# A change to a kernel

A Trainium2 kernel in raw Bass. Each change is traced through the code before it is run; then its result is given, and at the end why.

## The inputs

The reference program's inputs, by name, type and shape:

~~~text
L0_attn_x: float32 [2, 4096, 256]
L0_attn_norm_w: float32 [256]
L0_attn_in_proj_w: float32 [1024, 256]
L0_attn_conv_w: float32 [512, 1, 4]
L0_attn_conv_b: float32 [512]
L0_attn_x_proj_w: float32 [48, 512]
L0_attn_dt_proj_w: float32 [512, 16]
L0_attn_dt_proj_b: float32 [512]
L0_attn_A_log: float32 [512, 16]
L0_attn_D_param: float32 [512]
L0_attn_out_proj_w: float32 [256, 512]
L0_ffn_gate_w: float32 [8, 256]
L0_ffn_w1: float32 [8, 512, 256]
L0_ffn_w2: float32 [8, 256, 512]
L0_ffn_w3: float32 [8, 512, 256]
~~~

## The kernel

This version passes the check below. Parts that the changes do not touch are left out, as marked.

~~~python
from contextlib import ExitStack
import concourse.bass as bass
from concourse import mybir
F32 = mybir.dt.float32
ALU = mybir.AluOpType
ACT = mybir.ActivationFunctionType
AX = mybir.AxisListType
P = 128
LN_EPS = 1e-5
RMS_EPS = 1.1920928955078125e-07
JITTER2 = 0.02
def wait(eng, sem, value):
    if not isinstance(value, int) or value > 0:
        eng.wait_ge(sem, value)
def at_col(table, i):
    return table[:, i:i + 1] if isinstance(i, int) else table[:, bass.ds(i, 1)]
def build(nc, x, norm_w, inT_d, conv_w, conv_b, xpT_d, dtT_d, dt_b, A_log, D_par, outT_d, gwT_d, w1T_d, w2T_d, w3T_d, out):
    BATCH, SEQ, DM = x.shape
    DI = conv_w.shape[0]
    TAPS = conv_w.shape[2]
    NS = A_log.shape[1]
    R = dtT_d.shape[0]
    E = gwT_d.shape[1]
    HID = w1T_d.shape[2]
    T = 256
    NT = T // P
    KD = DM // P
    CH = DI // P
    IC = HID // P
    U = CH * NS // 2
    assert U == 32 and BATCH == 2 and NT == 2
    ROWS = R + 2 * NS
    BIAS_ROW = 64
    HALO = TAPS - 1
    JB = SEQ // T
    RING = 8
# ... lines 37 to 55 stand in the diff
        def sb(name, shape, dt=F32):
            return ctx.enter_context(nc.sbuf_tensor(name, shape, dt))
        def psum(name, shape, dt=F32):
            return ctx.enter_context(nc.psum_tensor(name, shape, dt))
        def sem(name):
            return ctx.enter_context(nc.semaphore(name))
        ROW = DM + 2
        part = TILES * ROW
        W = sb("W", [P, part + 8 * 1024])
        expert = KD * HID
        wt = W[:, 0:WSLOTS * 3 * expert].rearrange("p (r m) -> p r m", r=WSLOTS)
        w1 = wt[:, :, 0:expert].rearrange("p r (k i) -> p r k i", k=KD)
        w3 = wt[:, :, expert:2 * expert].rearrange("p r (k i) -> p r k i", k=KD)
# ... lines 69 to 76 stand in the diff
        xpT = sb("xpT", [P, CH, ROWS])
        dtT = sb("dtT", [BIAS_ROW + 1, DI])
        cb_row = dtT[BIAS_ROW:BIAS_ROW + 1, :]
        KDT = ROWS + 1
        gwT = sb("gwT", [P, KD, E])
        nw = sb("nw", [P, KD])
        cw = sb("cw", [P, CH, TAPS])
        dpar = sb("dpar", [P, CH])
# ... lines 85 to 87 left out
        ident = sb("ident", [P, P])
        mean = scratch[5][:, 512:576]
        vv, yy, aa = [scratch[5][:, at:at + 2 * TILES].rearrange("p (k t) -> p k t", k=2) for at in (576, 704, 832)]
        rstd = yy[:, 0, :]
# ... lines 92 to 95 left out
        nm = sb("nm", [P, TILES])
# ... lines 97 to 120 left out
        xtT = sb("xtT", [P, KD, P])
        ones = xtT[:, 0, :]
# ... lines 123 to 129 stand in the diff
        G = psum("G", [P, 2, HID])
# ... lines 131 to 151 stand in the diff
        lg = scratch[0][:, 0:TILES * E].rearrange("p (t e) -> p t e", e=E)
        lgabs = scratch[0][:, TILES * E:2 * TILES * E].rearrange("p (t e) -> p t e", e=E)
        bnst = scratch[2][:, 0:TILES * 6].rearrange("p (t k) -> p t k", k=6)
# ... lines 155 to 161 stand in the diff
        rows_v = out.rearrange("b (j r) d -> b j r d", r=T)
        out_v = out.rearrange("b (j t p) d -> b j p t d", p=P, t=NT)
        MOMENTS, FINISH, NEWTON = 8, 4, 4
# ... lines 165 to 171 stand in the diff
            for _ in range(k):
                j, b = (j, 0) if b else (j - 1, 1)
                if isinstance(j, int) and j < 0:
# ... lines 175 to 194 left out
        def tiles_at(j, b, v, stage):
            known = isinstance(j, int)
            for k in range(PER):
                at = k * 2 * U // PER + stage
                if at == U * b + v and not (known and (j < J0 or j == JB - 2 and k >= LAST or j == JB - 1)):
                    return (j - J0) * PER + k, k
# ... lines 201 to 230 stand in the diff
        block = ctx.enter_context(nc.Block())
        @block.sync
        def _(sp):
            def load_x(j, b):
                n = number(j, b)
                sp.wait_ge(s_inT, 16)
                if isinstance(n, int) and n < 3:
                    wait(sp, s_xn, 2 * n)
# ... lines 239 to 241 left out
            def reload_x(j, b):
                n = number(j, b)
                sp.wait_ge(s_inT, 16)
# ... lines 245 to 253 left out
            def load_b(j, b, r):
# ... lines 255 to 257 left out
                wait(sp, s_dbu, 32 * n + 4 * (r + 1 - BRING))
                sp.dma_start(bbc[:, r % BRING], b_dram[b][2 * r:2 * r + 2, :].partition_broadcast(P)).then_inc(s_b[r % BRING], 16)
            def store_out(j, b):
                sp.wait_ge(s_res, number(j, b) + 1)
                sp.dma_start(out_v[b, j], res).then_inc(s_mamba, 16)
            def first_weights(g):
                e = sp.value_load(at_col(eid[0:1, :], g), min_val=0, max_val=E - 1)
                for to, src in ((w1, w1T_d), (w3, w3T_d), (w2, w2T_d)):
                    sp.dma_start(to[:, g], src[bass.ds(e, 1)].rearrange("a (k p) i -> p (a k) i", p=P)).then_inc(s_w[g], 16)
            def load_weights(g, r, to, src, free):
                e = sp.value_load(at_col(eid[0:1, :], g), min_val=0, max_val=E - 1)
# ... lines 269 to 281 stand in the diff
                    sp.dma_start(x_all[:, n // 2, n % 2, :, 0:DM], x_v[n % 2, n // 2]).then_inc(s_xall[g], 16)
# ... lines 283 to 288 stand in the diff
            for g in range(3, len(XGROUPS)):
                load_all(g)
            load_x(0, 1)
# ... lines 292 to 311 stand in the diff
                for v in range(32):
                    if v % 4 == 0 and v // 4 + LEAD < 8:
# ... lines 314 to 321 stand in the diff
                        store_out(*prv)
                    if due("result", v - 2) and nxt and after(*nxt):
# ... lines 324 to 338 stand in the diff
            run(sp, step)
            reload_x(JB - 1, 1)
            store_out(JB - 1, 1)
            sp.wait_ge(s_bst, 16 * 2 * JB)
            sp.wait_ge(s_mamba, 16 * 2 * JB)
# ... lines 344 to 369 stand in the diff
                    pool.wait_ge(s_sc, 16 * NTILES)
                pool.wait_ge(s_mamba, 16 * (n + 1))
                pool.dma_start(rows_v[n % 2, n // 2], moe_dram[n * T:(n + 1) * T, :], accum_op=ALU.add,
                               max_dma_last_dim=4 * 4 * DM).then_inc(s_add, 16)
            def make_dbu(blk, v):
# ... lines 375 to 379 left out
                if q == 0:
                    wait(pool, s_htr, g - RING + 2)
                    wait(pool, s_carry, NS * n + s + 1 - RING // 2)
# ... lines 383 to 389 left out
            def w_minus_1(j, b):
                pool.tensor_scalar(tmpA[:, :, :], tmpB[:, :, :], 1.0, -1.0, ALU.add, ALU.add).then_inc(s_wm, 1)
            def correction(j, b):
                n = number(j, b)
                pool.wait_ge(s_wm, n + 1)
                pool.tensor_tensor(tmpA[:, :, :], tmpB[:, :, :], tmpA[:, :, :], ALU.subtract).then_inc(s_corr, 1)
            def make_delta(j, b):
# ... lines 397 to 399 left out
                pool.tensor_tensor(delta[:, b], delta[:, b], tmpA[:, :, :], ALU.add).then_inc(s_delta, 1)
# ... lines 401 to 404 left out
            pool.memset(ident[:, :], 0.0).then_inc(s_id, 1)
            pool.wait_ge(s_id, 1)
            pool.affine_select(out=ident[:, :], in_=ident[:, :], compare_op=ALU.not_equal, fill=1.0, base=0,
                               pattern=[[-1, P]], channel_multiplier=1).then_inc(s_id, 1)
            pool.memset(ones[:, :], 1.0).then_inc(s_id, 1)
            pool.wait_ge(s_id, 3)
# ... lines 411 to 417 stand in the diff
            pool.wait_ge(s_id, 6)
            pool.memset(one_row, 1.0).then_inc(s_id, 1)
            pool.wait_ge(s_id, 7)
            pool.memset(dtT[0:ROWS, :], 0.0).then_inc(s_id, 1)
# ... lines 422 to 431 stand in the diff
            w_minus_1(0, 0)
            correction(0, 0)
# ... lines 434 to 437 left out
            def step(j, b):
                nxt = after(j, b)
                for v in range(32):
                    if nxt and due("wm", v):
# ... lines 442 to 447 stand in the diff
                        make_dbu(nxt, v + AHEAD - 32)
                    if nxt:
# ... lines 450 to 452 left out
                            correction(*nxt)
                        if due("delta", v):
# ... lines 455 to 463 stand in the diff
                        add_result(i)
            run(pool, step)
            add_result(2 * JB - 1)
        @block.scalar
        def _(act):
            def dispatch_T(i):
# ... lines 470 to 475 stand in the diff
                act.activation(yy[:, :, lo:TILES], vv[:, :, lo:TILES], ACT.Ln).then_inc(s_rs0, 1)
            def first_rsqrt_exp():
                lo = EARLY * NT
                act.wait_ge(s_rs0, 1)
                act.activation(yy[:, :, lo:TILES], yy[:, :, lo:TILES], ACT.Exp, scale=-0.5).then_inc(s_rs0, 1)
# ... lines 481 to 488 stand in the diff
                    act.activation(xr[:, t, :], xraw[:, t, :], ACT.Identity, bias=at_col(nrs, q),
                                   scale=at_col(rs, q)).then_inc(s_xn, 1)
            def residual(j, b):
                n = number(j, b)
                act.wait_ge(s_xres, 16 * (n + 1))
                for t in range(NT):
                    q = NT * n + t
                    act.activation(xraw[:, t, :], xraw[:, t, :], ACT.Identity, bias=at_col(nm, q),
                                   scale=at_col(onep, q)).then_inc(s_oacc, 1)
            def evacuate_rT(j, b):
                n = number(j, b)
                act.wait_ge(s_tr, n + 1)
                wait(act, s_zmm, 2 * (n - 1))
                act.copy(xrT[:, b], FB[:, :, :]).then_inc(s_xT, 1)
            def logits():
                act.wait_ge(s_plg, TILES)
                act.copy(lg[:, :, :], LG).then_inc(s_lg, 1)
                act.activation(lgabs[:, :, :], LG, ACT.Abs).then_inc(s_lg, 1)
            def route_exp():
                act.wait_ge(s_nd, 1)
                act.activation(scratch[3], scratch[3], ACT.Exp, scale=-1.0).then_inc(s_rexp, 1)
            def tile_step(j, b, v):
                if at := tiles_at(j, b, v, XT_COPY):
                    g, k = at
# ... lines 513 to 523 stand in the diff
                    g, k = at
# ... lines 525 to 532 stand in the diff
                wait(act, s_sp, 2 * n)
                wait(act, s_halo, 2 * n)
# ... lines 535 to 540 left out
            def copy_xs(j, b, q):
                n = number(j, b)
                act.wait_ge(s_xsmm, 2 * n + q + 1)
                src = FA if q else FB
                act.copy(xs[:, 2 * q:2 * q + 2, HALO:HALO + T], src[:, :, :]).then_inc(s_xs, 1)
            def tanh_u(j, b, q):
                n = number(j, b)
                act.wait_ge(s_conv, 2 * n + q + 1)
                wait(act, s_z, 2 * (n - 1))
                act.activation(tmpB[:, 2 * q:2 * q + 2, :], (FA if q else FB)[:, :, :], ACT.Tanh,
                               scale=0.5).then_inc(s_tu, 1)
# ... lines 552 to 580 left out
            def tanh_z(j, b, q):
# ... lines 582 to 585 left out
                act.activation(tmpB[:, 2 * q:2 * q + 2, :], (FA if q else FB)[:, :, :], ACT.Tanh,
                               scale=0.5).then_inc(s_tz, 1)
            def make_da(blk, v):
# ... lines 589 to 592 left out
                wait(act, s_scan, 32 * n + v - 1)
# ... lines 594 to 601 left out
            def front(j, b):
# ... lines 603 to 609 left out
                copy_xdbc(j, b)
                abs_dt(j, b, 0)
# ... lines 612 to 629 stand in the diff
            act.activation(nega[:, :, :], alog[:, :, :], ACT.Exp).then_inc(s_nega, 1)
            front(0, 0)
            first_rsqrt()
            copy_cT(0, 0)
# ... lines 634 to 639 stand in the diff
                for v in range(32):
                    if v < 31:
# ... lines 642 to 644 left out
                    if v % 2 == 0:
# ... lines 646 to 651 stand in the diff
                        if v == LOGITS:
                            logits()
                        if v == ROUTE:
# ... lines 655 to 690 left out
        def _(dve):
# ... lines 692 to 715 left out
            def refine(lo, hi):
                to = slice(lo, hi)
                dve.wait_ge(s_rs0, 2)
# ... lines 719 to 722 left out
            def tables(lo, hi):
                to = slice(lo, hi)
                chain(dve.tensor_copy(rs[:, to], yy[:, 1, to]))
                chain(dve.scalar_tensor_tensor(out=nm[:, to], in0=mean[:, to], scalar=-1.0, in1=yy[:, 0, to],
                                               op0=ALU.mult, op1=ALU.mult))
# ... lines 728 to 737 stand in the diff
                done += 1
                ins.then_inc(s_route, 1)
                dve.wait_ge(s_route, done)
            def four(i):
                return scratch[i].rearrange("p (w t e) -> p w t e", w=2, e=E)
            def route():
# ... lines 744 to 747 left out
                diff, diffc, equal, keep, onehot, tmp = (four(i) for i in (2, 3, 4, 5, 6, 7))
                link(dve.memset(starts, 1.0))
                link(dve.memset(sv[:, :, 0:1], 0.0))
                dve.wait_ge(s_lg, 2)
# ... lines 752 to 758 left out
                dve.tensor_scalar(scratch[3], scratch[2], 0.0, None, ALU.max).then_inc(s_nd, 1)
# ... lines 760 to 771 left out
                link(dve.scalar_tensor_tensor(out=scratch[6][:, 512:1024], in0=count, scalar=1.0,
                                              in1=scratch[4][:, 512:1024], op0=ALU.is_equal, op1=ALU.mult))
                dve.wait_ge(s_rexp, 1)
                link(dve.tensor_tensor(scratch[7], scratch[3], scratch[5], ALU.mult))
                total = scratch[3][:, 0:2 * TILES]
                link(dve.tensor_reduce(total, scratch[7].rearrange("p (q e) -> p q e", e=E), AX.X, ALU.add))
# ... lines 778 to 784 stand in the diff
                for w in range(2):
                    link(dve.tensor_copy(bye[:, :, w, :], oh[:, w].rearrange("p t e -> p e t")))
                starts = scratch[7]
                link(dve.memset(starts, 1.0))
                link(dve.memset(starts.rearrange("p (e q) -> p e q", e=E)[:, :, 0:1], 0.0))
# ... lines 790 to 793 left out
                dve.wait_ge(s_route, done)
                dve.tensor_copy(small[:, 1, :], small[:, 0, :]).then_inc(s_tot, 1)
                dve.wait_ge(s_cnt, 1)
# ... lines 797 to 801 left out
                link(dve.tensor_tensor(small[:, 6, :], small[:, 5, :], small[:, 4, :], ALU.subtract))
                link(dve.scalar_tensor_tensor(out=small[:, 7, :], in0=small[:, 6, :], scalar=float(P),
                                              in1=small[:, 2, :], op0=ALU.mult, op1=ALU.add))
                add = small[:, 7, :].unsqueeze(2).to_broadcast([P, E, 2 * TILES])
                link(dve.tensor_tensor(rank_e, rank_e, add, ALU.add))
# ... lines 807 to 822 stand in the diff
                    dve.wait_ge(s_th, g + 1)
                    dve.scalar_tensor_tensor(out=ha[:, :], in0=ha[:, :], scalar=1.0, in1=G[:, 0, :],
                                             op0=ALU.add, op1=ALU.mult).then_inc(s_a2, 1)
            def tile_ha(j, b, v):
                if at := tiles_at(j, b, v, MULT):
                    g, k = at
                    dve.wait_ge(s_h3, g + 1)
                    dve.wait_ge(s_a2, g + 1)
                    dve.tensor_tensor(ha[:, :], ha[:, :], G[:, 1, :], ALU.mult).then_inc(s_ha, 1)
            def silu_u(j, b, q):
                n = number(j, b)
                dve.wait_ge(s_tu, 2 * n + q + 1)
                wait(dve, s_ymm, 2 * (n - 1))
                dve.scalar_tensor_tensor(out=u2[:, b, 2 * q:2 * q + 2, :], in0=tmpB[:, 2 * q:2 * q + 2, :], scalar=1.0,
                                         in1=(FA if q else FB)[:, :, :], op0=ALU.add, op1=ALU.mult).then_inc(s_u, 1)
            def relu_ln(j, b, q):
                n = number(j, b)
                dve.wait_ge(s_ln, n + 1)
                dve.scalar_tensor_tensor(out=delta[:, b, 2 * q:2 * q + 2, :], in0=(FA if q else FB)[:, :, :], scalar=0.0,
                                         in1=lnw[:, 2 * q:2 * q + 2, :], op0=ALU.max, op1=ALU.add).then_inc(s_sp, 1)
# ... lines 843 to 865 left out
            def silu_z(j, b, q):
                n = number(j, b)
                dve.wait_ge(s_tz, 2 * n + q + 1)
                wait(dve, s_omm, NT * n)
                dve.scalar_tensor_tensor(out=zs[:, 2 * q:2 * q + 2, :], in0=tmpB[:, 2 * q:2 * q + 2, :], scalar=1.0,
                                         in1=(FA if q else FB)[:, :, :], op0=ALU.add, op1=ALU.mult).then_inc(s_z, 1)
# ... lines 872 to 877 left out
            def result(j, b):
# ... lines 879 to 881 left out
                wait(dve, s_mamba, 16 * n)
                dve.tensor_tensor(res, FA[:, :, :], xraw[:, :, :], ALU.add).then_inc(s_res, 1)
            stats(0)
# ... lines 885 to 895 stand in the diff
                              ALU.mult).then_inc(s_prep, 1)
            for at, to, by in ((0, R, 0.5), (R, R + NS, 0.25), (R + NS, ROWS, 0.5)):
                dve.tensor_scalar(xpT[:, :, at:to], xpT[:, :, at:to], by, None, ALU.mult).then_inc(s_prep, 1)
            dve.wait_ge(s_nega, 1)
            dve.tensor_scalar(nega[:, :, :], nega[:, :, :], -1.0, None, ALU.mult).then_inc(s_prep, 1)
            dve.tensor_scalar(hdpar[:, :], dpar[:, :], 0.5, None, ALU.mult).then_inc(s_prep, 1)
            dve.wait_ge(s_prep, KD + 6)
            dve.tensor_tensor(dskip[:, :, :], ident[:, :].unsqueeze(1).to_broadcast([P, CH, P]),
                              hdpar[:, :].unsqueeze(2).to_broadcast([P, CH, P]), ALU.mult).then_inc(s_prep, 1)
            dve.wait_ge(s_outT, 16)
# ... lines 906 to 913 left out
            moments(EARLY * NT, TILES)
            for q in range(2):
# ... lines 916 to 923 stand in the diff
                for v in range(32):
                    scan(j, b, v)
                    if u := lagged(j, b, v, LAG):
# ... lines 927 to 937 stand in the diff
                        if q := due("gate_y", v, 2):
# ... lines 939 to 957 left out
        def _(pe):
# ... lines 959 to 984 left out
            def in_proj(b, q, half):
                dst = FA if q else FB
                for c in range(2):
                    at = half * DI + (2 * q + c) * P
# ... lines 989 to 1010 left out
            def conv(j, b, c):
# ... lines 1012 to 1015 left out
                dst = (FA if q else FB)[:, c % 2, :]
# ... lines 1017 to 1045 left out
            def transpose_h(blk, u):
# ... lines 1047 to 1051 left out
                wait(pe, s_acc, 32 * n + u - 1)
# ... lines 1053 to 1055 left out
            def y_mm(j, b, q):
# ... lines 1057 to 1059 left out
                dst = FA if q else FB
# ... lines 1061 to 1064 left out
                for m in range(2):
                    c = 2 * q + m
                    for k in range(NT):
                        i = pe.matmul(dst[:, m, k * P:(k + 1) * P], yT[:, b, k, c * P:(c + 1) * P], ident[:, :],
                                      start=False, stop=True, skip_group_check=True)
                i.then_inc(s_ymm, 1)
            def count_ranks():
                pe.wait_ge(s_tot, 1)
# ... lines 1073 to 1085 stand in the diff
                    pe.wait_ge(s_xtT, g + 1)
                    pe.wait_ge(s_w[k % WSLOTS], 48 * filled(j, b, v, H1))
                    wait(pe, s_yo, g)
# ... lines 1089 to 1092 left out
                    i.then_inc(s_h1, 1)
                if at := tiles_at(j, b, v, H3):
# ... lines 1095 to 1099 left out
                    i.then_inc(s_h3, 1)
                if at := tiles_at(j, b, v, Y):
                    g, k = at
                    pe.wait_ge(s_ha, g + 1)
# ... lines 1104 to 1106 left out
                    i.then_inc(s_y2, 1)
# ... lines 1108 to 1115 left out
            pe.wait_ge(s_id, 10)
            transpose_x(0, 0)
            pe.wait_ge(s_prep, KD)
# ... lines 1119 to 1124 stand in the diff
            pe.wait_ge(s_prep, KD + 4)
            xproj_mm(0, 0)
# ... lines 1127 to 1130 left out
            def step(j, b):
                nxt = after(j, b)
                prv = before(j, b)
                for v in range(32):
# ... lines 1135 to 1137 left out
                    if 0 <= unit(j, b, v) - 2 < PAIRS:
                        dispatch_logits(unit(j, b, v) - 2)
                    if unit(j, b, v) < PAIRS:
# ... lines 1141 to 1146 stand in the diff
                        if q := due("y", v, 2):
                            y_mm(*prv, q - 1)
# ... lines 1149 to 1205 left out
~~~

## The check

Each version is built for the chip and then run in the instruction-level simulator with its race detector on. The run must end, and the outputs must be finite and agree with the reference within bounds. A version can fail by a data race, a semaphore race, a deadlock, NaN or inf, wrong values, a read of memory that it has not written, or a refusal by the build. The simulator fills memory that was never written with NaN and refuses most reads of bytes that still belong to an earlier tile.

## Change 1, to the kernel above

~~~diff
--- before.py
+++ after.py
@@ -37,19 +37,18 @@
     AHEAD = 3
     LAG = 4
     ZROWS = 2
-    ZSTEP = 2
+    ONEHOTS = 8
     TILES = BATCH * SEQ // P
     SLOTTED = TILES * 2 + E
-    J0 = 3
-    PER = 12
-    WSLOTS = 4
+    J0 = 1
+    PER = 10
+    WSLOTS = 5
     BRING = 4
     LEAD = 2
-    META = 4
+    META = 5
     PAIRS = TILES // NT
     EARLY = 2
-    NPRE = 8
-    LOW_TILES = TILES + TILES // 2
+    NPRE = 2
     NTILES = 2 * TILES + E - 1
     LAST = NTILES - PER * (JB - 2 - J0)
     with ExitStack() as ctx:
@@ -69,8 +68,8 @@
         w2 = wt[:, :, 2 * expert:3 * expert].rearrange("p r (k h) -> p r k h", k=IC)
         xall = W[:, 0:part].rearrange("p (t d) -> p t d", t=TILES)
         late = W[:, WSLOTS * 3 * expert:part]
-        xt = late[:, 0:DM]
-        yo = late[:, DM:3 * DM].rearrange("p (r d) -> p r d", r=2)
+        xt = late[:, 0:2 * ROW].rearrange("p (r d) -> p r d", r=2)
+        yo = late[:, 2 * ROW:2 * ROW + 2 * DM].rearrange("p (r d) -> p r d", r=2)
         scratch = [W[:, part + i * 1024:part + (i + 1) * 1024] for i in range(8)]
         inT = sb("inT", [P, KD, 2 * DI])
         outT = sb("outT", [P, CH, DM])
@@ -123,7 +122,10 @@
         below = xtT[:, 1, :]
         fill = sb("fill", [P, ZROWS * ROW])
         ha = fill[:, 0:HID]
-        meta = sb("meta", [P, META, 2])
+        token = sb("token", [P, META], mybir.dt.uint32)
+        weight = sb("weight", [P, META, 2])
+        tokens = sb("tokens", [P, 2 * TILES], mybir.dt.int32)
+        spare = sb("spare", [P, 1])
         zs = sb("zs", [P, CH, T])
         DA = psum("DA", [P, 2, 2, T])
         HT = psum("HT", [P, NT, DI])
@@ -131,21 +133,22 @@
         FA = psum("FA", [P, 2, T])
         FB = psum("FB", [P, 2, T])
         b_dram = nc.dram_tensor("b_dram", (2, NS, T), F32).ap()
-        xbuf = nc.dram_tensor("xbuf", (SLOTTED * P, ROW), F32).ap()
+        xn_dram = nc.dram_tensor("xn_dram", (TILES * P + P, ROW), F32).ap()
         moe_dram = nc.dram_tensor("moe_dram", (TILES * P + P, DM), F32).ap()
         (s_par, s_prep, s_id, s_x, s_xres, s_xn, s_oacc, s_tr, s_xT, s_xsmm, s_zmm, s_xs, s_halo, s_conv, s_tu,
          s_u, s_xpmm, s_xdbc, s_bst, s_btmm, s_ct, s_dtmm, s_abs, s_et, s_wm, s_ln, s_sp, s_corr, s_delta, s_du,
          s_da, s_dbu, s_scan, s_carry, s_htr, s_acc, s_ymm, s_tz, s_z, s_y, s_omm, s_res,
-         s_mamba, s_zsrc, s_zfill, s_stats, s_rstd, s_nrm, s_inT, s_outT, s_nega, s_rs0, s_ptr, s_pev, s_plg, s_lg, s_nd, s_rexp,
-         s_route, s_tot, s_cnt, s_slot, s_disp, s_xt, s_xtr, s_xtT, s_h1, s_h3, s_th, s_a2, s_ha,
-         s_y2, s_yo, s_sc, s_mz, s_add, s_gate, s_iota, s_disp2) = [sem(n) for n in """
+         s_mamba, s_zsrc, s_xnd, s_stats, s_rstd, s_nrm, s_inT, s_outT, s_nega, s_rs0, s_ptr, s_pev, s_plg, s_lg, s_nd, s_rexp,
+         s_route, s_tot, s_cnt, s_slot, s_oh, s_xtr, s_xtT, s_h1, s_h3, s_th, s_a2, s_ha,
+         s_y2, s_yo, s_sc, s_mz, s_add, s_gate, s_iota, s_inv, s_gt, s_ix, s_idx, s_nw, s_bias) = [sem(n) for n in """
             s_par s_prep s_id s_x s_xres s_xn s_oacc s_tr s_xT s_xsmm s_zmm s_xs s_halo s_conv s_tu
             s_u s_xpmm s_xdbc s_bst s_btmm s_ct s_dtmm s_abs s_et s_wm s_ln s_sp s_corr s_delta s_du
             s_da s_dbu s_scan s_carry s_htr s_acc s_ymm s_tz s_z s_y s_omm s_res
-            s_mamba s_zsrc s_zfill s_stats s_rstd s_nrm s_inT s_outT s_nega s_rs0 s_ptr s_pev s_plg s_lg s_nd s_rexp
-            s_route s_tot s_cnt s_slot s_disp s_xt s_xtr s_xtT s_h1 s_h3 s_th s_a2 s_ha
-            s_y2 s_yo s_sc s_mz s_add s_gate s_iota s_disp2""".split()]
+            s_mamba s_zsrc s_xnd s_stats s_rstd s_nrm s_inT s_outT s_nega s_rs0 s_ptr s_pev s_plg s_lg s_nd s_rexp
+            s_route s_tot s_cnt s_slot s_oh s_xtr s_xtT s_h1 s_h3 s_th s_a2 s_ha
+            s_y2 s_yo s_sc s_mz s_add s_gate s_iota s_inv s_gt s_ix s_idx s_nw s_bias""".split()]
         s_w = [sem(f"s_w{i}") for i in range(WSLOTS)]
+        s_xt = [sem(f"s_xt{i}") for i in range(2)]
         s_b = [sem(f"s_b{i}") for i in range(BRING)]
         XGROUPS = [(0, 2), (2, 4)] + [(n, n + 4) for n in range(4, 2 * JB, 4)]
         s_xall = [sem(f"s_xall{i}") for i in range(len(XGROUPS))]
@@ -155,7 +158,14 @@
         pxT = scratch[6].rearrange("p (k d t) -> p k d t", k=2, d=KD)
         zrow = fill[:, :].rearrange("p (r d) -> p r d", d=ROW)
         gate = scratch[1][:, 0:2 * TILES]
-        slot = scratch[6][:, 512:512 + 2 * TILES].bitcast(mybir.dt.uint32)
+        onehot = W[:, part + 4 * 1024:part + 4 * 1024 + ONEHOTS * (P + SLOTTED)].rearrange("p (r c) -> p r c", r=ONEHOTS)
+        hi, lo, tokv = [scratch[1][:, at:at + 2 * TILES] for at in (128, 256, 384)]
+        hi_i = scratch[1][:, 512:512 + 2 * TILES].bitcast(mybir.dt.int32)
+        slot_i = scratch[1][:, 640:640 + 2 * TILES].bitcast(mybir.dt.int32)
+        its = scratch[2][:, 0:SLOTTED]
+        idxf, index, second_of, first_of = [scratch[0][:, at * SLOTTED:(at + 1) * SLOTTED] for at in range(4)]
+        index = index.bitcast(mybir.dt.uint32)
+        INV = G[:, 1, 0:SLOTTED]
         LG = G[:, 1, :].rearrange("p (t e) -> p t e", e=E)
         PX = G[:, 0, :].rearrange("p (d t) -> p d t", d=KD)
         x_v = x.rearrange("b (j t p) d -> b j p t d", p=P, t=NT)
@@ -165,7 +175,8 @@
         EARLY_DONE = EARLY * NT + MOMENTS + FINISH
         LATE_MOMENTS = EARLY_DONE + (TILES - EARLY * NT) + MOMENTS
         NPREP = KD + 8
-        NPAR = 16 * 9
+        NCLEAR = 16 * (TILES // ZROWS + 2)
+        NPAR = 16 * 6
         def number(j, b):
             return j * 2 + b
         def before(j, b, k=1):
@@ -201,30 +212,30 @@
                 if at - 2 * U == U * b + v and not (known and (j <= J0 or j == JB - 1)):
                     return (j - J0 - 1) * PER + k, k
             return None
-        def filled(j, b, v, stage):
+        def filled(j, b, v, stage, ring=WSLOTS):
             for k in range(PER):
                 at = k * 2 * U // PER + stage
                 if at == U * b + v:
-                    return (j - J0) * (PER // WSLOTS) + k // WSLOTS + 1
+                    return (j - J0) * (PER // ring) + k // ring + 1
                 if at - 2 * U == U * b + v:
-                    return (j - J0 - 1) * (PER // WSLOTS) + k // WSLOTS + 1
-        ADD_FROM = 26
+                    return (j - J0 - 1) * (PER // ring) + k // ring + 1
+        ADD_FROM = 50
         def add_slot(j, b, v):
             at = (j - JB + 2) * 2 * U + U * b + v - ADD_FROM if isinstance(j, int) and j >= JB - 2 else -1
-            return at // 3 if at >= 0 and at % 3 == 0 and at // 3 < 2 * JB - 1 else None
+            return at // 2 if at >= 0 and at % 2 == 0 and at // 2 < 2 * JB - 1 else None
         SLOTS = {"z": 0, "tanh_z": 2, "silu_z": 3, "y": 4, "gate_y": 7, "out": 8, "oacc": 9, "result": 11,
                  "normalise": 5, "transpose": 8, "copy_xT": 10, "xs0": 10, "xs1": 12, "copy_xs0": 12, "copy_xs1": 14,
                  "conv": 13, "tanh_u0": 15, "silu_u0": 16, "tanh_u1": 17, "silu_u1": 18, "x_proj": 18, "copy_xdbc": 20,
                  "dt": 20, "abs": 22, "exp": 24, "ln": 25, "sp": 26, "wm": 26, "corr": 26, "delta": 28, "du": 28,
                  "cT": 28, "copy_cT": 30}
         LOGITS, ROUTE = 2, 3
-        DISPATCH = 8
         def unit(j, b, v):
             return U * number(j, b) + v if isinstance(j, int) else 2 * U * JB
         def second(j, b):
             return isinstance(j, int) and number(j, b) == 1
-        XT, XT_COPY, H1, H3, TANH, A2, MULT, Y, YO, SCATTER = 0, 2, 2, 3, 4, 5, 5, 5, 7, 9
-        W1_LOAD, W3_LOAD, W2_LOAD = 6, 7, 9
+        INDEX, GATHER = 0, 1
+        XT, XT_COPY, H1, H3, TANH, A2, MULT, Y, YO, SCATTER = 5, 7, 7, 8, 9, 10, 10, 10, 12, 14
+        W1_LOAD, W3_LOAD, W2_LOAD = 11, 12, 14
         def due(name, v, parts=1):
             k = v - SLOTS[name]
             return k + 1 if 0 <= k < parts else 0
@@ -269,13 +280,6 @@
                 sp.wait_ge(s_inT, 16)
                 sp.wait_ge(free, g - WSLOTS + 1)
                 sp.dma_start(to[:, r], src[bass.ds(e, 1)].rearrange("a (k p) i -> p (a k) i", p=P)).then_inc(s_w[r], 16)
-            def load_tile(g, r):
-                wait(sp, s_xtr, g)
-                src = xbuf.rearrange("(g p) d -> g p d", p=P)[g]
-                sp.dma_start(xt[:, :], src[:, 0:DM]).then_inc(s_xt, 16)
-                if not isinstance(g, int) or g >= META:
-                    sp.wait_ge(s_sc, 16 * (g - META + 1))
-                sp.dma_start(meta[:, r, :], src[:, DM:ROW]).then_inc(s_xt, 16)
             x_all = xall.rearrange("p (j b t) d -> p j b t d", b=BATCH, t=NT)
             def load_all(g):
                 for n in range(*XGROUPS[g]):
@@ -283,6 +287,11 @@
             sp.dma_start(xraw[:, :, :], x_v[0, 0]).then_inc(s_x, 16)
             load_all(0)
             sp.dma_start(inT[:, :, :], inT_d.rearrange("(k p) n -> p k n", p=P)).then_inc(s_inT, 16)
+            sp.wait_ge(s_id, 10)
+            sp.dma_start(cb_row.rearrange("o (c p) -> o c p", p=P),
+                         conv_b.rearrange("p c -> c p").unsqueeze(0), allow_slow_non_contiguous=True).then_inc(s_bias, 16)
+            sp.dma_start(dtT[ROWS:KDT, :].rearrange("o (c p) -> o c p", p=P),
+                         dt_b.rearrange("p c -> c p").unsqueeze(0), allow_slow_non_contiguous=True).then_inc(s_bias, 16)
             load_all(1)
             load_all(2)
             sp.dma_start(outT[:, :, :], outT_d.rearrange("(c p) n -> p c n", p=P)).then_inc(s_outT, 16)
@@ -292,20 +301,19 @@
             store_b(0, 0)
             for r in range(LEAD):
                 load_b(0, 0, r)
-            zrows = xbuf.rearrange("(g r p) d -> g p r d", p=P, r=ZROWS)
             mrows = moe_dram[0:TILES * P, :].rearrange("(g p r) d -> g p r d", p=P, r=ZROWS)
-            def clear(j, b, v):
-                i = U * number(j, b) + v
-                if i == 0:
-                    sp.wait_ge(s_zsrc, 2)
-                for g in range(ZSTEP * i, ZSTEP * i + ZSTEP):
-                    if g < SLOTTED // ZROWS:
-                        sp.dma_start(zrows[g], zrow).then_inc(s_zfill, 16)
-                g = i - U * 2
-                if 0 <= g < TILES // ZROWS:
-                    sp.dma_start(mrows[g], zrow[:, :, 0:DM]).then_inc(s_mz, 16)
-                if g == TILES // ZROWS:
+            xn_rows = xn_dram[0:TILES * P, :].rearrange("(g t p) d -> g p t d", p=P, t=8)
+            def clear(g):
+                if g == 0:
+                    sp.wait_ge(s_zsrc, 1)
+                    sp.dma_start(xn_dram[TILES * P:TILES * P + P, :], zrow[:, 0, :]).then_inc(s_mz, 16)
+                sp.dma_start(mrows[g], zrow[:, :, 0:DM]).then_inc(s_mz, 16)
+                if g == TILES // ZROWS - 1:
                     sp.dma_start(moe_dram[TILES * P:TILES * P + P, :], zrow[:, 0, 0:DM]).then_inc(s_mz, 16)
+            def store_normalised():
+                sp.wait_ge(s_gate, 2)
+                for g in range(TILES // 8):
+                    sp.dma_start(xn_rows[g], xall[:, 8 * g:8 * g + 8, :]).then_inc(s_xnd, 16)
             def step(j, b):
                 nxt = after(j, b)
                 prv = before(j, b)
@@ -314,8 +322,8 @@
                         load_b(j, b, v // 4 + LEAD)
                     elif v % 4 == 0 and nxt:
                         load_b(*nxt, v // 4 + LEAD - 8)
-                    if isinstance(j, int) and number(j, b) < 4:
-                        clear(j, b, v)
+                    if unit(j, b, v) < TILES // ZROWS:
+                        clear(unit(j, b, v))
                     if v == SLOTS["transpose"] and prv:
                         reload_x(*prv)
                     if due("result", v - 1) and prv:
@@ -324,15 +332,12 @@
                         load_x(*after(*nxt))
                     if due("copy_xdbc", v - 1) and nxt:
                         store_b(*nxt)
-                    if unit(j, b, v) == U * 5 + 12:
-                        sp.wait_ge(s_disp, 16 * LOW_TILES)
-                        sp.wait_ge(s_disp2, 16 * (2 * TILES - LOW_TILES))
-                        sp.wait_ge(s_slot, 2)
-                        load_tile(0, 0)
-                    if (g := unit(j, b, v) - U * 5 - 13) >= 0 and g % 4 == 0 and g // 4 < WSLOTS:
-                        first_weights(g // 4)
-                    if (at := tiles_at(j, b, v, XT + 1)) and not (isinstance(at[0], int) and at[0] == NTILES - 1):
-                        load_tile(at[0] + 1, (at[1] + 1) % META)
+                    if unit(j, b, v) == U + ROUTE + 1:
+                        store_normalised()
+                        sp.wait_ge(s_xnd, 16 * (TILES // 8))
+                        sp.wait_ge(s_slot, 1)
+                        for g in range(WSLOTS):
+                            first_weights(g)
                     for stage, to, src, free in ((W1_LOAD, w1, w1T_d, s_h1), (W3_LOAD, w3, w3T_d, s_h3), (W2_LOAD, w2, w2T_d, s_y2)):
                         if (at := tiles_at(j, b, v, stage)) and not (isinstance(at[0], int) and at[0] + WSLOTS >= NTILES):
                             load_weights(at[0] + WSLOTS, at[1] % WSLOTS, to, src, free)
@@ -344,26 +349,26 @@
             sp.wait_ge(s_add, 16 * 2 * JB)
         @block.gpsimd
         def _(pool):
-            def dispatch(i):
-                if i == 0:
-                    pool.wait_ge(s_slot, 1)
-                    pool.wait_ge(s_zfill, 16 * (SLOTTED // ZROWS))
-                    pool.wait_ge(s_nrm, TILES)
-                if i == TILES:
-                    pool.wait_ge(s_disp, 16 * TILES)
-                    pool.tensor_copy(xall[:, :, DM + 1], gate[:, TILES:2 * TILES]).then_inc(s_gate, 1)
-                    pool.wait_ge(s_gate, 1)
-                pool.indirect_dma_start(xbuf[:, :], bass.IndirectOffsetOnAxis(ap=slot[:, i:i + 1], axis=0),
-                                        xall[:, i % TILES, :], None
-                                        ).then_inc(s_disp if i < LOW_TILES else s_disp2, 16)
+            def choose(g, r):
+                if isinstance(g, int) and g == 0:
+                    pool.wait_ge(s_idx, 1)
+                pool.tensor_copy(token[:, r:r + 1], at_col(index, g)).then_inc(s_ix, 1)
+            def gather_ready(g):
+                pool.wait_ge(s_ix, g + 1)
+                if not isinstance(g, int) or g > 1:
+                    pool.wait_ge(s_xtr, g - 1)
+                    pool.wait_ge(s_gt, 2 * (g - 1))
+            def gather(g, k):
+                if isinstance(g, int) and g == 0:
+                    pool.wait_ge(s_xnd, 16 * (TILES // 8))
+                    pool.wait_ge(s_mz, NCLEAR)
+                pool.indirect_dma_start(xt[:, k % 2, :], None, xn_dram[:, :],
+                                        bass.IndirectOffsetOnAxis(ap=token[:, k % META:k % META + 1], axis=0)).then_inc(s_xt[k % 2], 16)
             def scatter_ready(g):
                 pool.wait_ge(s_yo, g + 1)
                 wait(pool, s_sc, 16 * g)
             def scatter(g, r):
-                if isinstance(g, int) and g == 0:
-                    pool.wait_ge(s_mz, 16 * (TILES // ZROWS + 1))
-                index = meta[:, r, 0:1].bitcast(mybir.dt.uint32)
-                pool.indirect_dma_start(moe_dram[:, :], bass.IndirectOffsetOnAxis(ap=index, axis=0),
+                pool.indirect_dma_start(moe_dram[:, :], bass.IndirectOffsetOnAxis(ap=token[:, r:r + 1], axis=0),
                                         yo[:, r % 2, :], None, compute_op=ALU.add).then_inc(s_sc, 16)
             def add_result(n):
                 if n == 0:
@@ -411,7 +416,7 @@
             pool.affine_select(out=below[:, :], in_=ones[:, :], compare_op=ALU.is_gt, fill=0.0, base=0,
                                pattern=[[1, P]], channel_multiplier=-1).then_inc(s_id, 1)
             pool.iota(eid[:, :], [[1, SLOTTED]], base=0, channel_multiplier=0).then_inc(s_iota, 1)
-            pool.iota(xall[:, :, DM].bitcast(mybir.dt.int32), [[P, TILES]], base=0, channel_multiplier=1).then_inc(s_iota, 1)
+            pool.iota(tokens[:, :], [[TILES * P, 2], [P, TILES]], base=1, channel_multiplier=1).then_inc(s_iota, 1)
             pool.memset(mhalf, -0.5).then_inc(s_id, 1)
             pool.wait_ge(s_id, 5)
             pool.memset(xdbc[32:64, :], 1.0).then_inc(s_id, 1)
@@ -422,10 +427,7 @@
             pool.wait_ge(s_id, 8)
             pool.memset(halo[:, :, :, :], 0.0).then_inc(s_id, 1)
             pool.memset(carry[:, :, :, :], 0.0).then_inc(s_id, 1)
-            spare = zrow[:, :, DM].bitcast(mybir.dt.int32)
             pool.memset(fill[:, :], 0.0).then_inc(s_zsrc, 1)
-            pool.wait_ge(s_zsrc, 1)
-            pool.iota(spare, [[0, ZROWS]], base=TILES * P, channel_multiplier=1).then_inc(s_zsrc, 1)
             pool.wait_ge(s_stats, EARLY * NT + MOMENTS)
             pool.tensor_tensor(yy[:, :, 0:EARLY * NT], vv[:, :, 0:EARLY * NT], mhalf, ALU.pow).then_inc(s_rstd, 1)
             exp_ready(0, 0)
@@ -442,6 +444,8 @@
                         exp_ready(*nxt)
                     if at := tiles_at(j, b, v, SCATTER):
                         scatter_ready(at[0])
+                    if at := tiles_at(j, b, v, GATHER):
+                        gather_ready(at[0])
                     if v + AHEAD < 32:
                         make_dbu((j, b), v + AHEAD)
                     elif nxt:
@@ -455,9 +459,10 @@
                             make_delta(*nxt)
                         if due("du", v):
                             make_du(*nxt)
-                    i = unit(j, b, v) - U - DISPATCH
-                    if 0 <= i < 2 * TILES:
-                        dispatch(i)
+                    if at := tiles_at(j, b, v, GATHER):
+                        gather(at[0], at[1])
+                    if at := tiles_at(j, b, v, INDEX):
+                        choose(at[0], at[1] % META)
                     if at := tiles_at(j, b, v, SCATTER):
                         scatter(at[0], at[1] % META)
                     if (i := add_slot(j, b, v)) is not None:
@@ -470,6 +475,10 @@
                 act.wait_ge(s_ptr, i + 1)
                 wait(act, s_plg, NT * (i - 1))
                 act.copy(pxT[:, i % 2], PX).then_inc(s_pev, 1)
+            def normalise_all(i):
+                for q in range(NT * i, NT * i + NT):
+                    act.activation(xall[:, q, 0:DM], xall[:, q, 0:DM], ACT.Identity, bias=at_col(nm, q),
+                                   scale=at_col(rstd, q)).then_inc(s_nrm, 1)
             def first_rsqrt():
                 lo = EARLY * NT
                 act.wait_ge(s_stats, LATE_MOMENTS)
@@ -481,8 +490,6 @@
             def normalise(j, b):
                 n = number(j, b)
                 act.wait_ge(s_x, 16 * (n + 1))
-                if isinstance(n, int) and n == EARLY:
-                    act.wait_ge(s_stats, LATE_MOMENTS + NEWTON + FINISH)
                 wait(act, s_delta, n)
                 for t in range(NT):
                     q = NT * n + t
@@ -513,11 +520,18 @@
                     act.wait_ge(s_xtr, g + 1)
                     wait(act, s_h3, g)
                     act.copy(xtT[:, :, :], G[:, 1, 0:DM].rearrange("p (k t) -> p k t", k=KD)).then_inc(s_xtT, 1)
+                    r = k % META
+                    act.wait_ge(s_idx, 1)
+                    act.activation(weight[:, r, 0:1], xt[:, k % 2, DM + 1:ROW], ACT.Identity,
+                                   scale=at_col(second_of, g)).then_inc(s_gt, 1)
+                    act.wait_ge(s_gt, 2 * g + 1)
+                    act.activation(weight[:, r, 1:2], xt[:, k % 2, DM:DM + 1], ACT.Identity, bias=weight[:, r, 0:1],
+                                   scale=at_col(first_of, g)).then_inc(s_gt, 1)
                 if at := tiles_at(j, b, v, TANH):
                     g, k = at
                     act.wait_ge(s_h1, g + 1)
                     if isinstance(g, int) and g == 0:
-                        act.wait_ge(s_mz, 16 * (TILES // ZROWS + 1))
+                        act.wait_ge(s_mz, NCLEAR)
                     wait(act, s_y2, g)
                     act.activation(ha[:, :], G[:, 0, :], ACT.Tanh, scale=0.5).then_inc(s_th, 1)
                 if at := tiles_at(j, b, v, YO):
@@ -525,8 +539,9 @@
                     act.wait_ge(s_y2, g + 1)
                     if not isinstance(g, int) or g > 1:
                         act.wait_ge(s_sc, 16 * (g - 1))
+                    act.wait_ge(s_gt, 2 * g + 2)
                     act.activation(yo[:, k % 2, :], G[:, 0, 0:DM], ACT.Identity,
-                                   scale=meta[:, k % META, 1:2]).then_inc(s_yo, 1)
+                                   scale=weight[:, k % META, 1:2]).then_inc(s_yo, 1)
             def halo_in(j, b):
                 n = number(j, b)
                 wait(act, s_conv, 2 * n)
@@ -612,18 +627,14 @@
                 abs_dt(j, b, 1)
                 exp_dt(j, b)
                 ln_dt(j, b)
-            for dst, src in ((nw, norm_w), (dpar, D_par)):
-                act.dma_start(dst[:, :], src).then_inc(s_par, 16)
+            act.dma_start(nw[:, :], norm_w).then_inc(s_nw, 16)
             act.dma_start(cw[:, :, :], conv_w.rearrange("(c p) o k -> p c (o k)", p=P)).then_inc(s_par, 16)
             act.dma_start(alog[:, :, :], A_log.rearrange("(c p) s -> p c s", p=P)).then_inc(s_par, 16)
             act.dma_start(xpT[:, :, :], xpT_d.rearrange("(c p) r -> p c r", p=P)).then_inc(s_par, 16)
-            act.dma_start(gwT[:, :, :], gwT_d.rearrange("(k p) e -> p k e", p=P)).then_inc(s_par, 16)
+            act.dma_start(dpar[:, :], D_par).then_inc(s_par, 16)
             act.wait_ge(s_id, 10)
             act.dma_start(dtT[0:R, :], dtT_d).then_inc(s_par, 16)
-            act.dma_start(dtT[ROWS:KDT, :].rearrange("o (c p) -> o c p", p=P),
-                          dt_b.rearrange("p c -> c p").unsqueeze(0), allow_slow_non_contiguous=True).then_inc(s_par, 16)
-            act.dma_start(cb_row.rearrange("o (c p) -> o c p", p=P),
-                          conv_b.rearrange("p c -> c p").unsqueeze(0), allow_slow_non_contiguous=True).then_inc(s_par, 16)
+            act.dma_start(gwT[:, :, :], gwT_d.rearrange("(k p) e -> p k e", p=P)).then_inc(s_par, 16)
             act.wait_ge(s_stats, EARLY_DONE)
             normalise(0, 0)
             act.wait_ge(s_par, NPAR)
@@ -634,6 +645,9 @@
             first_rsqrt_exp()
             act.wait_ge(s_prep, NPREP)
             make_da((0, 0), 0)
+            act.wait_ge(s_stats, LATE_MOMENTS + NEWTON + FINISH)
+            for i in range(NPRE):
+                normalise_all(i)
             def step(j, b):
                 nxt = after(j, b)
                 prv = before(j, b)
@@ -646,6 +660,8 @@
                         if u := lagged(j, b, v // 2, 1, NS):
                             keep_carry(*u)
                     tile_step(j, b, v)
+                    if unit(j, b, v) + NPRE < PAIRS:
+                        normalise_all(unit(j, b, v) + NPRE)
                     if 0 <= unit(j, b, v) - 1 < PAIRS:
                         dispatch_T(unit(j, b, v) - 1)
                     if second(j, b):
@@ -728,10 +744,6 @@
                 chain(dve.scalar_tensor_tensor(out=nrs[:, to], in0=mean[:, to], scalar=-1.0, in1=yy[:, 1, to],
                                                op0=ALU.mult, op1=ALU.mult))
                 chain(dve.tensor_scalar(onep[:, to], yy[:, 0, to], 1.0, None, ALU.add))
-            def normalise_all(i):
-                for q in range(NT * i, NT * i + NT):
-                    dve.tensor_scalar(xall[:, q, 0:DM], xall[:, q, 0:DM], at_col(mean, q), at_col(rstd, q),
-                                      ALU.subtract, ALU.mult).then_inc(s_nrm, 1)
             done = 0
             def link(ins):
                 nonlocal done
@@ -778,7 +790,9 @@
                 twice = scratch[3][:, 2 * TILES:4 * TILES]
                 link(dve.tensor_scalar(twice, total, 2.0, None, ALU.mult))
                 link(dve.reciprocal(gate[:, :], twice))
-                link(dve.tensor_copy(xall[:, :, DM + 1], gate[:, 0:TILES]))
+                for w in range(2):
+                    dve.wait_ge(s_route, done)
+                    dve.tensor_copy(xall[:, :, DM + w], gate[:, w * TILES:(w + 1) * TILES]).then_inc(s_gate, 1)
             def place():
                 bye = scratch[4].rearrange("p (e w t) -> p e w t", e=E, w=2)
                 oh = four(6)
@@ -807,16 +821,36 @@
                 link(dve.scalar_tensor_tensor(out=rank, in0=rank, scalar=-1.0, in1=scratch[4], op0=ALU.add, op1=ALU.mult))
                 where = scratch[3][:, 0:2 * TILES]
                 link(dve.tensor_reduce(where, rank.rearrange("p (e q) -> p q e", e=E), AX.X, ALU.add))
-                dve.tensor_copy(slot[:, :], where).then_inc(s_slot, 1)
-                its = scratch[2][:, 0:SLOTTED]
+                link(dve.tensor_copy(slot_i, where))
+                link(dve.tensor_single_scalar(hi_i, slot_i, 7, ALU.logical_shift_right))
+                link(dve.tensor_copy(hi, hi_i))
+                link(dve.scalar_tensor_tensor(out=lo, in0=hi, scalar=-float(P), in1=where, op0=ALU.mult, op1=ALU.add))
                 dve.wait_ge(s_iota, 2)
                 cmp = W[:, part + 5 * 1024:part + 5 * 1024 + SLOTTED * E].rearrange("p (i e) -> p i e", e=E)
+                link(dve.tensor_copy(tokv, tokens[:, :]))
                 link(dve.tensor_copy(its, eid[:, :]))
                 link(dve.tensor_tensor(cmp, its.unsqueeze(2).to_broadcast([P, SLOTTED, E]),
                                        small[:, 5, :].unsqueeze(1).to_broadcast([P, SLOTTED, E]), ALU.is_ge))
                 link(dve.tensor_reduce(scratch[3][:, 0:SLOTTED], cmp, AX.X, ALU.add))
-                dve.wait_ge(s_slot, 1)
                 dve.tensor_scalar(eid[:, :], scratch[3][:, 0:SLOTTED], float(E - 1), None, ALU.min).then_inc(s_slot, 1)
+            def invert():
+                for q in range(2 * TILES):
+                    wait(dve, s_inv, q - ONEHOTS + 1)
+                    dve.tensor_scalar(onehot[:, q % ONEHOTS, 0:P], its[:, 0:P], lo[:, q:q + 1], None,
+                                      ALU.is_equal).then_inc(s_oh, 1)
+                    dve.tensor_scalar(onehot[:, q % ONEHOTS, P:P + SLOTTED], its, hi[:, q:q + 1], tokv[:, q:q + 1],
+                                      ALU.is_equal, ALU.mult).then_inc(s_oh, 1)
+                dve.wait_ge(s_inv, 2 * TILES)
+                absent = scratch[3][:, 0:SLOTTED]
+                link(dve.tensor_scalar(absent, INV, 0.0, None, ALU.is_equal))
+                link(dve.tensor_scalar(second_of, INV, TILES * P + 0.5, None, ALU.is_ge))
+                link(dve.tensor_scalar(first_of, second_of, -1.0, 1.0, ALU.mult, ALU.add))
+                link(dve.scalar_tensor_tensor(out=idxf, in0=second_of, scalar=-float(TILES * P), in1=INV,
+                                              op0=ALU.mult, op1=ALU.add))
+                link(dve.tensor_scalar(spare[:, :], tokv[:, 0:1], float(TILES * P), None, ALU.add))
+                link(dve.scalar_tensor_tensor(out=idxf, in0=absent, scalar=spare[:, 0:1], in1=idxf,
+                                              op0=ALU.mult, op1=ALU.add))
+                dve.tensor_scalar(index, idxf, -1.0, None, ALU.add).then_inc(s_idx, 1)
             def tile_a2(j, b, v):
                 if at := tiles_at(j, b, v, A2):
                     g, k = at
@@ -885,11 +919,12 @@
             moments(0, EARLY * NT)
             dve.wait_ge(s_rstd, 1)
             tables(0, EARLY * NT)
-            dve.wait_ge(s_par, NPAR)
+            dve.wait_ge(s_nw, 16)
             dve.wait_ge(s_inT, 16)
             for k in range(KD):
                 dve.tensor_scalar(inT[:, k, :], inT[:, k, :], nw[:, k:k + 1], None, ALU.mult).then_inc(s_prep, 1)
             dve.wait_ge(s_id, 10)
+            dve.wait_ge(s_par, NPAR)
             dve.tensor_tensor(cwd[:, :, :, :].rearrange("p c k i -> p (c k) i"),
                               ident[:, :].unsqueeze(1).to_broadcast([P, CH * TAPS, P]),
                               cw[:, :, :].rearrange("p c k -> p (c k)").unsqueeze(2).to_broadcast([P, CH * TAPS, P]),
@@ -916,8 +951,6 @@
                 relu_ln(0, 0, q)
             refine(EARLY * NT, TILES)
             tables(EARLY * NT, TILES)
-            for i in range(NPRE):
-                normalise_all(i)
             def step(j, b):
                 nxt = after(j, b)
                 prv = before(j, b)
@@ -927,11 +960,10 @@
                         add_state(*u)
                     tile_a2(j, b, v)
                     tile_ha(j, b, v)
-                    if unit(j, b, v) + NPRE < PAIRS:
-                        normalise_all(unit(j, b, v) + NPRE)
                     if second(j, b) and v == ROUTE:
                         route()
                         place()
+                        invert()
                     if prv:
                         if q := due("silu_z", v, 2):
                             silu_z(*prv, q - 1)
@@ -1073,13 +1105,18 @@
                 pe.wait_ge(s_lg, 2)
                 pe.matmul(G[:, 0, 0:E], below[:, :], small[:, 1, :], start=True, stop=True)
                 pe.matmul(G[:, 0, E:2 * E], ones[:, :], small[:, 1, :], start=True, stop=True).then_inc(s_cnt, 1)
+            def invert():
+                for q in range(2 * TILES):
+                    pe.wait_ge(s_oh, 2 * q + 2)
+                    pe.matmul(INV, onehot[:, q % ONEHOTS, 0:P], onehot[:, q % ONEHOTS, P:P + SLOTTED],
+                              start=(q == 0), stop=(q == 2 * TILES - 1)).then_inc(s_inv, 1)
             def tile_step(j, b, v):
                 if at := tiles_at(j, b, v, XT):
                     g, k = at
-                    pe.wait_ge(s_xt, 32 * (g + 1))
+                    pe.wait_ge(s_xt[k % 2], 16 * filled(j, b, v, XT, 2))
                     wait(pe, s_ha, g)
                     for c in range(KD):
-                        i = pe.transpose(G[:, 1, c * P:(c + 1) * P], xt[:, c * P:(c + 1) * P], ident[:, :])
+                        i = pe.transpose(G[:, 1, c * P:(c + 1) * P], xt[:, k % 2, c * P:(c + 1) * P], ident[:, :])
                     i.then_inc(s_xtr, 1)
                 if at := tiles_at(j, b, v, H1):
                     g, k = at
@@ -1119,6 +1156,7 @@
             xs_mm(0, 0, 0)
             xs_mm(0, 0, 1)
             pe.wait_ge(s_par, NPAR)
+            pe.wait_ge(s_bias, 32)
             pe.wait_ge(s_prep, KD + 1)
             for c in range(CH):
                 conv(0, 0, c)
@@ -1141,6 +1179,7 @@
                         dispatch_T(unit(j, b, v))
                     if second(j, b) and v == ROUTE:
                         count_ranks()
+                        invert()
                     if prv:
                         if q := due("z", v, 2):
                             z_mm(*prv, q - 1)
~~~

### Trace

1. The diff, in order.
- Constants: ZSTEP, NPRE 8 and LOW_TILES go. New: ONEHOTS=8, J0=1, PER=10, WSLOTS=5, META=5, NPRE=2.
- `xt` becomes two slots of ROW and `yo` moves after it. `meta` is replaced by `token`, `weight`, `tokens` and `spare`.
- DRAM `xbuf` becomes `xn_dram`; the semaphores are renamed, with `s_xt` now a pair.
- Aliases: `onehot` over scratch 4 to 6; `hi`, `lo`, `tokv` in scratch 1; index tables in scratch 0; `INV` in G bank 1.
- NPAR is 16*6, NCLEAR is new, `filled` takes a ring, and ADD_FROM and the stages move.
- SP: bias loads, `clear`, `store_normalised`, first weights.
- Pool: `dispatch` becomes `choose`/`gather`; `scatter` indexes `token`.
- ACT: `normalise_all` moves here; tile weights are computed here.
- DVE and PE: gate columns, slot split, `invert`.

2. Sizes. LG is viewed as (t e) inside G[:, 1, :], and `mean` is 64 wide, so TILES=64, E=8, HID=512 and SEQ=4096, JB=16. PX with NT*P=256 columns per d gives KD=2, DM=256, ROW=258. `part` = 64*258 = 16512. Weights take 5*3*1024 = 15360, leaving 1152. `xt` takes 516 and `yo` 512, together 1028, so they fit. SLOTTED=136, NTILES=135, LAST=135-10*13=5.

3. Parameter loads. `s_par` gets cw, alog, xpT, dpar, dtT and gwT: six, matching NPAR. `s_nw` reaches 16 before `inT` is scaled. The two bias loads give `s_bias` 32, and PE waits for 32 before `conv`. Both follow `s_id` 10, which follows the dtT memset. Closed.

4. Do ACT's in-place writes of `xall` race with DVE's statistics? ACT waits `s_stats` at LATE_MOMENTS+NEWTON+FINISH first, and `tables` ends that count, so `nm` and `rstd` exist. `refine` needs `s_rs0` 2, which ACT gives earlier in its program, so there is no cycle. nm = -mean*rstd matches the old subtract and multiply. Closed.

5. Does `store_normalised` read finished rows? `s_gate` 2 comes from `route`, which waits `s_lg` 2; `logits` waits `s_plg` TILES, over pairs that were normalised and transposed (the PE `s_nrm` wait is in lines left out). Weights overwrite `xall` only after `s_xnd` 128, which is all eight DMAs. Pool waits the same before gather 0. `s_mz` collects 32+2 increments, equal to NCLEAR.

6. `invert`. Trip q=0 writes slot 0, `s_oh` reaches 2, and PE waits 2. q=8 waits `s_inv` 1 before reusing slot 0. q=127 waits 120. `onehot` spans offsets 4096 to 6208, over `cmp` and old `mean`/`rstd`; `cmp` was read under `link`, and ACT's reads of `rstd` precede `s_lg`. `INV` shares its bank with LG; PE waited `s_lg` 2 in `count_ranks`, and DVE reads after `s_inv` 128. The first transpose into that bank needs `s_xt`, hence gather, hence `s_idx`. The Trainium skill's PSUM page says the first matmul clears the bits and the rest accumulate; `start=(q == 0)` does that.

7. Index arithmetic. A token's value is 1 + w*8192 + t*128 + p. An absent slot gives 0, then 1+p+8192, minus 1 gives 8192+p, a zeroed row of `xn_dram` and a spare row of `moe_dram`. A value of 8193 or more is second: minus 8192, minus 1. Both are in bounds.

8. Rings. Tile starts within a j are 0, 6, 12, 19, 25, 32, 38, 44, 51, 57. `filled(..., 2)` gives (j-1)*5+k//2+1, correct for `s_xt[k % 2]`. `gather_ready` waits `s_xtr` g-1 and `s_gt` 2(g-1), so tile g-2 has left its `xt` slot. For `token`, tile 5 is chosen at unit 32; scatter 2 at 26 waited for `s_sc` 32, so scatter 0 has landed. PER divides by 5, so k%5 follows g%5.

9. Does `yo` keep the same slot at both ends? ACT writes `yo[:, k % 2, :]`. Pool reads `yo[:, r % 2, :]` with `scatter(at[0], at[1] % META)`, so r = k % 5.
- k=0..4: r=k, slots 0,1,0,1,0 on both sides.
- k=5: r=0, Pool reads slot 0, ACT wrote slot 1.
- k=6: r=1, Pool reads 1, ACT wrote 0.
- k=9: r=4, Pool reads 0, ACT wrote 1.
With META=4, k%4%2 equals k%2; with 5 it does not. The suspicion holds.

10. What orders that read? Scatter 5 waits `s_yo` 6 and `s_sc` 80, then its DMA reads slot 0, which holds tile 4. ACT's YO for tile 6 writes slot 0 after `s_y2` 7, `s_gt` 14 and `act.wait_ge(s_sc, 16 * (g - 1))` = 80. Value 80 says scatters 0 to 4 landed, not scatter 5, whose completion brings 96. Gather 6 is at unit 39, before scatter 5 at 46, so the path through `s_xt`, `s_xtr` and `s_y2` does not carry scatter 5's completion either. The ACT write and the DMA read of yo[:, 0, :] are unordered. The sum is also wrong: tile 4's rows are added at tile 5's tokens.

11. Remaining places. Adds start at unit 50 of j=14; the last scatter is at 25+14=39. The last add in the loop is i=30 at 110, block 31 v=14, after SP's store at v=12. `weight` slots: by stage 7 of tile g, YO of g-1 waited for scatter g-3, so slot g-5 is free. SP's wait for `s_slot` at unit 36 depends on DVE, PE and ACT work that asks nothing later of SP. No cycle is seen.

12. Weighing. One mistake remains: the `yo` slot disagreement from tile 5. It gives wrong sums at the end, and before that an unordered access on `yo`, present at tile 6 whatever the timing, which the race detector meets during the run. The forecast is a data race, with wrong values as the second candidate.

Verdict before the run: it fails with a data race (chance of passing: 4 in 100).

### Result

The version failed with a data race.

~~~text
RaceCondition: Single-core race (core 0)
WRITE(W) without proper synchronization with prior op READ(W) that updates s_sc to 96, but this WRITE only waited on s_sc >= 80. The prior op is SDMA packets on SWDGE queue 0 (qPoolDynamic) engines 0,1,2,3,4,5,6,7,8,9,10,11,12,13,14,15 (#13 on engine 0).
Prior Instruction I-2018 :  PL DMACopy out=[dt.float32@moe_dram_set:[[256, 8320], [1, 256]]] in=[dt.float32@W_set+15876:[[24704, 128], [1, 256]], dt.uint32@token_set:[[5, 128], [1, 1]], R[Pool_last_index_2016]] queue=qPoolDynamic mode=Copy oob_is_err=True cce_op=AluOpType.add single_packet=False ant_dge_precooked=False  update:S[s_sc]+=16
Current Instruction I-4096 : ACT Activation wait:S[s_gt]>=14 out=[dt.float32@W_set+15876:[[24704, 128], [1, 256]]] in=[dt.float32@G_set:[[1024, 128], [1, 256]], 0, dt.float32@weight_set+3:[[10, 128], [1, 1]], 0] func=ActivationFunctionType.Identity  update:S[s_yo]++1
~~~

## Trying a fix

Steps 9 and 10 found this fault. I-2018 is scatter 5, reading `yo` slot 0 (15360+516=15876) and bringing `s_sc` to 96; I-4096 is tile 6's write after 80. `META = 5` set it off. The repair must pick Pool's `yo` slot by `k % 2`.

~~~diff
--- before.py
+++ after.py
@@ -368,7 +368,7 @@
                 pool.wait_ge(s_yo, g + 1)
                 wait(pool, s_sc, 16 * g)
-            def scatter(g, r):
-                pool.indirect_dma_start(moe_dram[:, :], bass.IndirectOffsetOnAxis(ap=token[:, r:r + 1], axis=0),
-                                        yo[:, r % 2, :], None, compute_op=ALU.add).then_inc(s_sc, 16)
+            def scatter(g, k):
+                pool.indirect_dma_start(moe_dram[:, :], bass.IndirectOffsetOnAxis(ap=token[:, k % META:k % META + 1], axis=0),
+                                        yo[:, k % 2, :], None, compute_op=ALU.add).then_inc(s_sc, 16)
             def add_result(n):
                 if n == 0:
@@ -465,5 +465,5 @@
                         choose(at[0], at[1] % META)
                     if at := tiles_at(j, b, v, SCATTER):
-                        scatter(at[0], at[1] % META)
+                        scatter(at[0], at[1])
                     if (i := add_slot(j, b, v)) is not None:
                         add_result(i)
~~~

Scatter g now reads the slot that tile g wrote, and ACT's wait for `s_sc` 16*(g-1) covers scatter g-2, the previous reader of that slot. `PER` is 10, so `k % 2` and `k % META` both continue across j. No count, tile size or semaphore changes. The remaining risk is a second fault later in the run, in the adds or in left-out lines; the printed waits show none, so a pass is expected. Chance of passing: 87 in 100.

The patched version passed the check.

The run confirms that the race is gone and that the outputs agree with the reference; the patched version was not run on a chip. The patch cures the fault: Pool now reads the `yo` slot that ACT wrote. It adds no wait and gives up neither an overlap nor a part of the change. The printed code shows no other place to mend. The two hunks ran only together. The try's "must" is too strict: a `META` of 10, which is even and divides `PER`, would also make the two reductions agree, though it was not run.

## Why change 1 failed

The deciding rule is the code's: both sides of a two-slot ring must pick the same slot for the same tile. The old `META` of 4 protected these lines, since `k % 4 % 2` equals `k % 2`. The Trainium skill's DMA page adds that only the full semaphore increment shows a DMA has finished. A chip would be harmed too: tiles k=5 to 9 of each full group of ten would scatter from the wrong slot whatever the timing, and the overwrite is unordered besides.

The trace in hindsight. The forecast of a data race was right. Steps 9 and 10 decided it and hold: step 9 ran k through both reductions, and step 10 named the pair that the run reported. The recount agrees on starts 0 to 57, tile 6's gather at unit 39, scatter 5 at unit 46, the `onehot` reuse wait of 120 at q=127 and `onehot` ending at 6208.

Step 5 rested on a PE wait in left-out lines and said so. The patched version settles, for the simulator, the doubts over `invert`, the `xt`, `token` and `weight` rings, the index tables and the SP wait at unit 36. The wrong sums that step 10 foresaw from tile 5 on have the same cause, and the patched version does not have them.

To carry over. When a change resizes one ring, look for an index already reduced by that ring's size and reduced again for another; `k % 5 % 2` is not `k % 2`, though `k % 4 % 2` is.
